# A change to a kernel

A Trainium2 kernel in raw Bass. Each change is traced through the code before it is run; then its result is given, and at the end why.

## The inputs

The reference program's inputs, by name, type and shape:

~~~text
x: float32 [16, 32, 128]
ctx_768: float32 [16, 512, 96]
L0_xattn_W_d2v: float32 [128, 96]
L0_xattn_b_d2v: float32 [128]
L0_xattn_W_img: float32 [128, 128]
L0_xattn_b_img: float32 [128]
L0_xattn_W_txt: float32 [128, 128]
L0_xattn_b_txt: float32 [128]
L0_xattn_W_att0: float32 [64, 128]
L0_xattn_b_att0: float32 [64]
L0_xattn_W_att1: float32 [64, 128]
L0_xattn_b_att1: float32 [64]
L0_xattn_W_f1: float32 [512, 256]
L0_xattn_b_f1: float32 [512]
L0_xattn_W_f2: float32 [128, 512]
L0_xattn_b_f2: float32 [128]
L0_attn_W_q: float32 [128, 128]
L0_attn_W_k: float32 [32, 128]
L0_attn_W_v: float32 [32, 128]
L0_attn_W_o: float32 [128, 128]
L0_ffn_gate_w1: float32 [128, 128]
L0_ffn_gate_b1: float32 [128]
L0_ffn_gate_w2: float32 [8, 128]
L0_ffn_gate_b2: float32 [8]
L0_ffn_W1: float32 [512, 128]
L0_ffn_b1: float32 [512]
L0_ffn_W2: float32 [128, 512]
L0_ffn_b2: float32 [128]
L0_ffn_TW1: float32 [8, 512, 128]
L0_ffn_Tb1: float32 [8, 512]
L0_ffn_TW2: float32 [8, 128, 512]
L0_ffn_Tb2: float32 [8, 128]
L1_xattn_Wq: float32 [128, 128]
L1_xattn_bq: float32 [128]
L1_xattn_Wk: float32 [96, 128]
L1_xattn_bk: float32 [128]
L1_xattn_Wv: float32 [96, 128]
L1_xattn_bv: float32 [128]
L1_xattn_Wo: float32 [128, 128]
L1_xattn_bo: float32 [128]
L1_attn_Wq: float32 [128, 128]
L1_attn_bq: float32 [128]
L1_attn_Wk: float32 [128, 128]
L1_attn_bk: float32 [128]
L1_attn_Wv: float32 [128, 128]
L1_attn_bv: float32 [128]
L1_attn_Wm: float32 [128, 128]
L1_attn_bm: float32 [128]
L1_ffn_w_freq_real: float32 [128, 128]
L1_ffn_w_freq_imag: float32 [128, 128]
L1_ffn_bias: float32 [128]
~~~

## The kernel

This version passes the check below. Parts that the changes do not touch are left out, as marked.

~~~python
import numpy as np
import concourse.bass as bass
from concourse import mybir
from contextlib import ExitStack
B, S, D = 16, 32, 128
P, DC = 512, 96
N = B * S
T = N // 128
CP = B * P
NCH = CP // 512
FF = 512
FC = FF // 128
# ... lines 13 to 15 left out
R = 4
# ... lines 17 to 34 left out
C_ID, C_COS, C_SIN = 0, 128, 192
# ... lines 36 to 43 left out
K_BK, K_BV, K_BQR = 9, 10, 11
K_Q1, K_K1, K_V1 = 15, 16, 17
K_B1, K_TB1 = 18, 22
K_END = K_TB1 + FC * E
R_TXT, R_A0, R_A1, R_F2, R_BO, R_BM, R_FB, R_B2, R_G2 = (128 * i for i in range(9))
R_BQ = R_G2 + E
R_END = R_BQ + 128
JX = 128 // E
RUN = 32
def perceiver(nc, x_in, ctx_in, wx_in, wa_in, w1_in, w2_in, const_in, cols_in, rows_in, out):
    f32, bf16, f16 = mybir.dt.float32, mybir.dt.bfloat16, mybir.dt.float16
    ALU, ACT, AX = mybir.AluOpType, mybir.ActivationFunctionType, mybir.AxisListType.X
    ctx = ExitStack()
    with ctx:
        def sb(name, shape, dt=f32):
            return ctx.enter_context(nc.sbuf_tensor(name, shape, dt))
        def sem(name):
            return ctx.enter_context(nc.semaphore(name))
        cx = sb("cx", [128, CP])
        yq = sb("yq", [128, CP])
        big = sb("big", [128, 2, CP])
        w1 = sb("w1", [128, E1 * FF])
        wa = sb("wa", [128, A_END])
        sa = sb("sa", [128, 2048 + B * R * 36])
        tern = sb("tern", [128, 2048], bf16)
        cst = sb("cst", [128, C_END])
# ... lines 70 to 77 stand in the diff
        maskb = sb("maskb", [128, 2, 128], bf16)
        noff = sb("noff", [128, 128], bf16)
        x = sb("x", [128, T, D])
        xn = sb("xn", [128, T, D])
        factors = sb("factors", [128, 128])
        tmp = sb("tmp", [128, T, D])
        fused = sb("fused", [128, T, D])
        xT = sb("xT", [128, N])
        qTs = sb("qTs", [128, N])
        bn = sb("bn", [128, T, 6])
        mv = sb("mv", [128, T, 2])
        veps = sb("veps", [128, T])
        rstd = sb("rstd", [128, T])
        mhalf = sb("mhalf", [128, T])
        sm = sb("sm", [128, 464])
        diag = sb("diag", [128, 128])
        avg = sb("avg", [128, B])
        avgq = sb("avgq", [128, B])
        avgb = sb("avgb", [128, B], bf16)
        qb = sb("qb", [128, T, D], bf16)
        qT = sb("qT", [128, N], bf16)
        csum = sb("csum", [128, B])
        meanv = sb("meanv", [128, B])
        flags = sb("flags", [128, 2], mybir.dt.int32)
        mb1 = sb("mb1", [128, FC, B])
        gsel = sb("gsel", [128, JX + 1])
        gw2 = sb("gw2", [128, E, JX])
        mix = sb("mix", [128, 512])
        lin = sb("lin", [128, 128])
        PS = ctx.enter_context(nc.psum_tensor("PS", [128, 8, 512], f32))
        w1_mix = nc.dram_tensor("w1_mix", (128, E * FF), f32, kind="Internal").ap()
        w2_mix = nc.dram_tensor("w2_mix", (128, E1 * FF), f32, kind="Internal").ap()
        gb_mix = nc.dram_tensor("gb_mix", (E1, FF + D), f32, kind="Internal").ap()
        kv_off = xT[:, 0:128]
        wx = sa[:, 0:2048]
        ft = mix[:, 256:512].rearrange("p (a b) -> p a b", a=2)
        kexp = sa[:, 0:2048].rearrange("p (h n) -> p h n", h=4)
        vexp = sa[:, 2048:].rearrange("p (b r c) -> p b r c", b=B, r=R)
        mixed_w = sa[:, 0:2 * B * 128].rearrange("p (s b n) -> p s b n", s=2, b=B)
        work = w1[:, FF:FF + 2048].rearrange("p (r n) -> p r n", r=4)
        wt = w1[:, FF + 2048:FF + 4096].rearrange("p (r n) -> p r n", r=4)
        xrep = w1[:, FF + 2048:FF + 4096]
        osum = w1[:, FF + 2048:FF + 3072].rearrange("p (v n) -> p v n", v=2)
        w2 = yq[:, 0:E1 * FF]
        flat = lambda a: a[:, :, :].rearrange("p t d -> p (t d)")
        tabs = [flat(xn), flat(tmp), flat(fused), qTs[:, :]]
        base_1 = qTs[:, :].rearrange("p (c f i) -> p c f i", c=FC, f=JX)
        mixed_2 = [a.rearrange("p (b x i) -> p b x i", b=B, x=JX) for a in (w1[:, FF:FF + 4096], sa[:, 0:4096])]
        u = yq[:, E1 * FF:E1 * FF + FC * N].rearrange("p (c n) -> p c n", c=FC)
        utok = yq[:, E1 * FF + FC * N:E1 * FF + FC * N + 512]
        gdiag = yq[:, 7680:7680 + B * JX].rearrange("p (b j) -> p b j", b=B)
        qe = yq[:, 0:4096].bitcast(f16).rearrange("p (r b n) -> p r b n", r=R, b=B)
        pt8 = yq[:, 4096:8192].rearrange("p (s n) -> p s n", s=8)
# ... lines 131 to 136 stand in the diff
        kst = big[:, :, :].rearrange("p a n -> p (a n)").bitcast(f16).rearrange("p (r n) -> p r n", r=R)
        ident = cst[:, C_ID:C_ID + 128]
        hm = cst[:, C_HM:C_HM + 4]
        rm = cst[:, C_RM:C_RM + 4]
        M_EXP0 = 19
        M_ATS, M_WB, M_SCB = 27, 28, 29
        M_V, M_G, M_SI, M_INV = 0, 20, 30, 40
        M_ABS, M_WS, M_TH, M_NTH = 50, 58, 66, 74
        M_SC = 82
        M_NMX, M_DEN, M_RD = 96, 104, 112
        M_Z4, M_RD64 = 124, 128
        M_AL, M_BE, M_ES, M_BKS, M_BQS, M_QB = 192, 193, 194, 195, 196, 200
        M_ABC = 204
        M_MX = 208
        M_HM = 224
        M_MAG, M_WA, M_G1S = 250, 251, 252
        M_SAM = 256
# ... lines 154 to 160 stand in the diff
        KEYS_IN_FF = ((10, 6), (11, 4), (12, 0), (13, 1), (14, 2), (15, 3))
# ... lines 162 to 168 stand in the diff
        N_MIX = 8 * FC
        RELAID_W1 = 16 * (2 * E + 1 + FC * FC + FC + 2)
        TAB_OF = lambda j: j % 3 if j < 8 else j % 4
        TAB_FREE = {j: 2 * (j - 3) + 2 for j in range(3, 8)} | {8: 14, 9: 16, 10: 12, 11: 16} | {j: 2 * (j - 4) + 2 for j in range(12, 16)}
        BANKS_2 = tuple((0, B, 2 * m, 2) for m in range(16))
        QUANT_POOL = ((8, 9, 10, 11, 12, 13, 14, 15), (8, 9, 10, 11, 12, 13, 14, 15), (9, 10, 11, 12, 13, 14, 15))
        QUANT_ACT = ((2, 5), (2, 6), (3, 7))
        QUANT_DVE = tuple(tuple(c for c in range(NCH) if c not in QUANT_POOL[i] + QUANT_ACT[i]) for i in range(3))
        P_BANK = (4, 6)
        PAIR_ORDER = (0, 2, 1, 3)
        MIX_BANK = (6, 7, 4, 5)
        def pt(i):
            return pt8[:, i % 12, :] if i % 12 < 8 else pt4[:, i % 12 - 8, :]
        def values_of(c, n=1):
            return cst[:, C_V0:C_V0 + VC] if c == 0 else cx[:, VC * (c - 1):VC * (c - 1 + n)]
        def pair_values(c, k, j):
            i = VC * max(c - 1, 0) + VC // 4 * k + HPAIR * j
            return cst[:, C_V0 + i:C_V0 + i + 32] if c == 0 else cx[:, i:i + 32]
        def head_queries(r, h):
            return qe[0:96, r, :, 32 * h:32 * h + 32]
        def split_queries(r):
            return qs16[0:96, r, :].rearrange("p (b q) -> p b q", q=S)
        def col(i, n=1):
            return cols[:, i:i + n]
        def row(i, n=128):
            return rows[:, i:i + n]
        def A(name, p=128):
            return wa[0:p, A_COL[name]:A_COL[name] + 128]
        def TW(name):
            c, n = X_COLS[name]
            return tern[:, c:c + n]
        names = ["ld_x", "factors", "ld_id", "ld_cnt", "ld_wf", "ld_ones", "ld_wx", "ld_wa", "ld_w1", "ld_w2", "ld_cst", "ld_cols", "ld_rows", "ld_gb", "relaid_w1", "relaid_w2", "kst_done",
                 "out_done", "consts", "casts", "wabs", "ws_ps", "ln_stats", "ln_veps", "ln_mv", "ln_rstd", "ln_out", "gm_diag", "gm_ps",
                 "ternary", "txt_q", "txt_tp", "txt_qT", "txt_ps", "fk_tok", "fk_tp", "fkT",
                 "scale_ready", "f2_scale", "vp_ev", "ft_ok", "ctx_sums", "clip_step", "flag_ok", "nan_ok", "quant_dve", "quant_act", "quant_pool", "ctx_mm", "ctx_ev",
                 "kv_off_ps", "kv_mm", "kv_ev", "sc_ps", "sc_max", "sc_exp", "sc_tp", "sc_tev", "sc_teva", "pv_ps", "pv_read",
                 "f1_in", "f1_tp", "f1_qT", "f1_ps", "f1_max", "f1_ev", "f2_qd", "f2_qa", "f2_ps", "x_up", "x_tile", "x_done", "k_plain",
                 "xt_ps", "xt_ev", "xrep_ok", "qk_ps", "q_ev", "k_evd", "k_eva", "v_ps", "v_ev", "vones", "sa_ps", "sa_sub", "sa_exp",
# ... lines 207 to 213 stand in the diff
        ld_tw = sem("ld_tw")
        ld_ctx = [sem(f"ld_ctx{i}") for i in range(8)]
        block = ctx.enter_context(nc.Block())
        def chunk(c):
            return slice(512 * c, 512 * c + 512)
        def tile(t):
            return slice(128 * t, 128 * t + 128)
        def unit(i):
            return slice(1024 * i, 1024 * i + 1024)
        def evacuated(layer, c):
            return c // 2 + 1 if layer == 0 else NCH // 2 + NCH * (layer - 1) + c + 1
        @block.sync
        def _(sp):
            sp.dma_start(x[:, :, :], x_in.rearrange("(t p) d -> p t d", p=128)).then_inc(s["ld_x"], 16)
            sp.dma_start(ident, const_in[:, C_ID:C_ID + 128]).then_inc(s["ld_id"], 16)
            sp.dma_start(cst[:, C_CNT:C_END], const_in[:, C_CNT:C_END]).then_inc(s["ld_cnt"], 16)
            sp.dma_start(wx[:, 0:X_FF], wx_in[:, 0:X_FF]).then_inc(s["ld_wx"], 16)
            w = CP // 8
            sp.dma_start(cx[DC:DC + 1, :].rearrange("p (k n) -> p k n", k=16),
                         ctx_in[DC:DC + 1, :].rearrange("p (k n) -> p k n", k=16)).then_inc(s["ld_ones"], 16)
            for i in range(8):
                sp.dma_start(cx[0:DC, i * w:(i + 1) * w], ctx_in[0:DC, i * w:(i + 1) * w]).then_inc(ld_ctx[i], 16)
            sp.dma_start(cols[:, :], cols_in).then_inc(s["ld_cols"], 16)
            sp.dma_start(wx[:, X_FF:2048], wx_in[:, X_FF:2048]).then_inc(s["ld_wf"], 16)
            sp.dma_start(cst[:, 128:C_CNT], const_in[:, 128:C_CNT]).then_inc(s["ld_cst"], 16)
            sp.dma_start(rows[:, :], rows_in[:, 0:R_END]).then_inc(s["ld_rows"], 16)
            sp.dma_start(wa[:, :], wa_in).then_inc(s["ld_wa"], 16)
            sp.dma_start(w1[:, 0:FF], w1_in[:, 0:FF]).then_inc(s["ld_w1"], 16)
# ... lines 242 to 263 left out
            def copy_keys(half):
# ... lines 265 to 267 left out
                for r in range(R):
                    for part in range(3):
                        sp.dma_start(kst[32 * part:32 * part + 32, r, c0:c0 + CP // 2],
# ... lines 271 to 279 left out
            sp.dma_start(w1[:, FF:E1 * FF], w1_mix).then_inc(ld_tw, 16)
# ... lines 281 to 284 left out
            sp.dma_start(big[96:99, :, :].rearrange("p a (k n) -> p (a k) n", n=128),
                         factors[96:99, :].unsqueeze(1).broadcast_to([3, 8 * NCH, 128])).then_inc(s["key_ones"], 16)
            for t in range(T):
                sp.wait_ge(s["x_done"], t + 1)
                sp.dma_start(out[128 * t:128 * t + 128, :], x[:, t, :]).then_inc(s["out_done"], 16)
            sp.wait_ge(s["out_done"], 16 * T)
        @block.gpsimd
        def _(pool):
            links = [0]
            def link(ins):
                links[0] += 1
                ins.then_inc(s["pool_link"], 1)
                pool.wait_ge(s["pool_link"], links[0])
            def rstd_of(n):
                for t in range(T):
                    pool.wait_ge(s["ln_veps"], T * n + t + 1)
                    pool.tensor_tensor(rstd[:, t:t + 1], veps[:, t:t + 1], mhalf[:, t:t + 1], ALU.pow)\
                        .then_inc(s["ln_rstd"], 1)
            pool.memset(mhalf[:, :], -0.5)
            link(pool.memset(sm[:, :], 0.0))
            pool.memset(s1(M_MAG), MAGIC)
            pool.memset(s1(M_QB + 2), 0.5)
            pool.memset(noff[:, :], -OFFSET)
            pool.memset(ones[:, :], 1.0).then_inc(s["consts"], 1)
            pool.memset(factors[:, :], MAX_FACTOR_PAIR).then_inc(s["factors"], 1)
            rstd_of(0)
            pool.wait_ge(s["scale_ready"], 1)
            link(pool.tensor_scalar(tmp[:, :, :], xn[:, :, :], s1(M_INV + 3), ROUND, ALU.mult, ALU.add))
# ... lines 313 to 319 stand in the diff
                pool.wait_ge(s["scale_ready"], layer + 2)
                pool.wait_ge(s["quant_dve"], sum(len(QUANT_DVE[i]) for i in range(layer + 1)))
                for c in QUANT_POOL[layer]:
                    pool.tensor_scalar(yq[0:pn, chunk(c)], src[0:pn, chunk(c)], sm[0:pn, M_INV + layer:M_INV + layer + 1],
                                       MAGIC, ALU.mult, ALU.add).then_inc(s["quant_pool"], 1)
            def value_ones(k):
                for b in range(B):
                    last = pool.tensor_copy(vexp[:, b, :, 32:36], rm.unsqueeze(1).broadcast_to([128, R, 4]))
                last.then_inc(s["vones"], 1)
            def denominator_ones(part):
                c0, n = VALUES[part][0][0], len(VALUES[part])
                pool.wait_ge(s["vp_ev"], c0 + n)
                if c0 == 0:
                    pool.memset(values_of(0).rearrange("p (j n) -> p j n", n=HPAIR)[:, :, 2 * HD:HPAIR], 1.0)\
                        .then_inc(s["v_ones"], 1)
                    c0, n = 1, n - 1
                if c0 + n == NCH:
                    pool.memset(cx[:, V_END:CP], 0.0).then_inc(s["v_ones"], 1)
                pool.memset(values_of(c0, n).rearrange("p (j n) -> p j n", n=HPAIR)[:, :, 2 * HD:HPAIR], 1.0)\
                    .then_inc(s["v_ones"], 1)
            def split_maximum(b):
                k = b % 2
                mx, scaled, rest = s1(M_MX + R * k, R), mscaled[:, k, :], mrest[:, k, :]
# ... lines 343 to 354 stand in the diff
            value_ones(0)
            rstd_of(1)
            denominator_ones(0)
            rstd_of(2)
            pool.wait_ge(s["ld_w1"], 16)
            pool.tensor_copy(base_1.rearrange("p c f i -> p c (f i)"), w1[:, 0:FF].rearrange("p (q c) -> p c q", c=FC))\
                .then_inc(s["base_ok"], 1)
            denominator_ones(1)
            pool.wait_ge(s["root_in"], 1)
            pool.tensor_tensor(s1(M_QB + 1), s1(M_QB), s1(M_QB + 2), ALU.pow).then_inc(s["root"], 1)
# ... lines 365 to 375 stand in the diff
        def _(act):
            links = [0]
            def link(ins):
                links[0] += 1
                ins.then_inc(s["act_link"], 1)
                act.wait_ge(s["act_link"], links[0])
            def affine(o, i, scale=1.0, bias=0.0, func=ACT.Identity, **kw):
                return nc.scalar.activation(o, i, func, bias=bias, scale=scale, **kw)
            act.wait_ge(s["ld_wx"], 16)
            act.wait_ge(s["consts"], 1)
            def weight_sums(n0, n1):
                for n, (c, w) in list(enumerate(X_COLS.values()))[n0:n1]:
                    last = nc.scalar.activation(big[:, int(n0 > 0), c:c + w], wx[:, c:c + w], ACT.Abs,
                                                 accum_out=s1(M_ABS + n))
                last.then_inc(s["wabs"], 1)
            weight_sums(0, 5)
            def quantise(layer, src, pn):
                act.wait_ge(s["scale_ready"], layer + 2)
                for c in QUANT_ACT[layer]:
                    affine(yq[0:pn, chunk(c)], src[0:pn, chunk(c)], scale=sm[0:pn, M_INV + layer:M_INV + layer + 1],
                           bias=sm[0:pn, M_MAG:M_MAG + 1]).then_inc(s["quant_act"], 1)
            def ctx_evacuate(layer, bias, with_sum=False, swapped=None):
                for c in range(NCH):
                    scale = s1(M_SC + layer)
                    if c >= NCH // 2 and swapped is not None:
                        scale, bias = s1(M_SCB), swapped
                    act.wait_ge(s["ctx_mm"], NCH * layer + c + 1)
                    kw = {"accum_out": avg[:, c:c + 1]} if with_sum else {}
                    affine(big[:, 0, chunk(c)], PS[:, c % 4, :], scale=scale, bias=bias, **kw)\
# ... lines 405 to 412 left out
            for i in range(NCH // 2):
                act.wait_ge(s["ctx_mm"], 2 * i + 2)
                a = 2 * (i % 3)
                affine(big[:, 0, unit(i)], PS[:, a:a + 2, :].rearrange("p a n -> p (a n)"), scale=s1(M_SC), bias=col(K_D2V))\
# ... lines 417 to 426 left out
            nc.scalar.copy(ft[:, 0, :], PS[:, 4, 0:128])
            affine(ft[:, 1, :], PS[:, 4, 128:256], scale=-1.0).then_inc(s["ft_ok"], 1)
            act.wait_ge(s["txt_tp"], 1)
            nc.scalar.copy(qT[:, :], PS[:, 6, 0:256].bitcast(bf16)).then_inc(s["txt_qT"], 1)
# ... lines 431 to 433 left out
            nc.scalar.copy(lin[:, :], PS[:, 6, 384:512]).then_inc(s["lin_ok"], 1)
            quantise(2, big[:, 0, :], 128)
            ctx_evacuate(2, col(K_ATT), swapped=s1(M_ATS))
            def key_high(c, bank):
                act.wait_ge(s["kp_ps"], c + 1)
                affine(khl[:, 0, chunk(c)], PS[:, bank, :], scale=s1(M_AL)).then_inc(s["kp_h"], 1)
            act.wait_ge(s["scales_ok"], 1)
            for j in range(2):
                act.wait_ge(s["fk_tp"], j + 1)
                affine(xT[:, :], PS[:, 7, :], scale=float(D) ** -0.5).then_inc(s["fkT"], 1)
                for n, t in enumerate(PAIR_ORDER):
# ... lines 445 to 447 left out
                    nc.scalar.activation(work[:, t, :], PS[:, t, :], ACT.Exp, bias=s1(M_NMX + t),
                                         accum_out=s1(M_DEN + t)).then_inc(s["sc_exp"], 1)
                for n in range(1, T, 2):
                    act.wait_ge(s["sc_tp"], T * j + n + 1)
                    nc.scalar.copy(wt[:, PAIR_ORDER[n], :], PS[:, 5, :]).then_inc(s["sc_teva"], 1)
# ... lines 453 to 456 left out
            nc.scalar.copy(qT[:, :], PS[:, 6, 0:256].bitcast(bf16)).then_inc(s["f1_qT"], 1)
            for fc in range(FC):
                act.wait_ge(s["f1_max"], fc + 1)
                affine(work[:, fc, :], PS[:, fc, :], scale=s1(M_SC + 5), bias=col(K_F1 + fc), func=ACT.Relu)\
# ... lines 461 to 463 left out
            for fc in (1, 3):
                act.wait_ge(s["f1_ev"], fc + 1)
                affine(wt[:, fc, :], work[:, fc, :], scale=s1(M_INV + 6), bias=s1(M_MAG)).then_inc(s["f2_qa"], 1)
            for c, bank in KEYS_IN_FF[1:]:
                key_high(c, bank)
            def context_values(part, step=None):
                for c, bank in VALUES[part] if step is None else VALUES[part][step:step + 1]:
                    act.wait_ge(s["vp_ps"], c + 1)
                    nc.scalar.copy(values_of(c).rearrange("p (j n) -> p j n", n=HPAIR)[:, :, 0:2 * HD],
                                   PS[:, bank, :].rearrange("p (j d) -> p j d", d=2 * HD)).then_inc(s["vp_ev"], 1)
            context_values(0)
            def rows_to_features(n):
                act.wait_ge(s["xt_ps"], n)
                nc.scalar.copy(xT[:, :], PS[:, 7, :]).then_inc(s["xt_ev"], 1)
            def self_attention(k):
# ... lines 479 to 481 left out
                affine(kexp[:, 2, :], mix[:, :], scale=hm[:, 2:3]).then_inc(s["k_eva"], 1)
                def head_values(half, h):
# ... lines 484 to 486 left out
                    affine(vexp[:, b0:b0 + 8, :, 8 * h:8 * h + 8], src[:, :, :, 8 * h:8 * h + 8],
                           scale=rm[:, h:h + 1]).then_inc(s["v_ev"], 1)
                def exponentials(r):
                    act.wait_ge(s["sa_sub"], R * k + r + 1)
                    nc.scalar.activation(work[:, r, :], work[:, r, :], ACT.Exp, scale=HEAD_SCALE)\
# ... lines 492 to 503 left out
                nc.scalar.copy(wt[:, 3, :], PS[:, 3, :]).then_inc(s["sa_teva"], 1)
# ... lines 505 to 513 left out
            for h in range(2):
                act.wait_ge(s["g_ps"], h + 1)
                affine(fused[:, 2 * h:2 * h + 2, :].rearrange("p t d -> p (t d)"), PS[:, h, 0:256], scale=1.0 / S,
                       bias=s1(M_G1S), func=ACT.Relu).then_inc(s["g_relu"], 1)
            def table_piece(j):
# ... lines 519 to 528 left out
                if j < 8:
                    src = w1[:, FF:E1 * FF].rearrange("p (m i c) -> p c i m", i=8, c=FC)[:, j // 2, 4 * (j % 2):4 * (j % 2) + 4, :]
                else:
                    src = w2[:, FF:E1 * FF].rearrange("p (m i) -> p i m", i=RUN)[:, 4 * (j - 8):4 * (j - 8) + 4, :]
                nc.scalar.copy(tabs[TAB_OF(j)].rearrange("p (i m) -> p i m", i=4), src).then_inc(s["tabs"], 1)
            def hidden_copy(c):
                act.wait_ge(s["h_ps"], c + 1)
                nc.scalar.copy(utok, PS[:, H_BANK, :]).then_inc(s["h_cp"], 1)
# ... lines 537 to 561 left out
            nc.scalar.activation(s1(M_EXP0), s1(M_Z4), ACT.Exp)
            for step in range(VALUES_AHEAD):
                context_values(2, step)
            rows_to_features(3)
            act.wait_ge(s["scales_ok"], 2)
            def long_queries(r):
                act.wait_ge(s["lq_ps"], r + 1)
                affine(kexp[:, r, :], PS[:, r, :], scale=s1(M_BE), bias=s1(M_BQS + r)).then_inc(s["lq_ev"], 1)
            def last_heads(r):
                act.wait_ge(s["lq_low"], r + 1)
                for h in (2, 3):
                    affine(head_queries(r, h), split_queries(r), scale=hm[0:96, h:h + 1]).then_inc(s["lq_e2"], 1)
            long_queries(0)
            long_queries(1)
            last_heads(0)
            long_queries(2)
            last_heads(1)
            long_queries(3)
            last_heads(2)
            last_heads(3)
            for step in range(VALUES_AHEAD, len(VALUES[2])):
                context_values(2, step)
            for n in range(R * B + LAG_T):
                b, r = n // R, n % R
                i = n - LAG_T
                if i >= 0:
# ... lines 588 to 599 stand in the diff
        @block.vector
        def _(dve):
            V = nc.vector
            links = [0]
            def link(ins):
                links[0] += 1
                ins.then_inc(s["dve_link"], 1)
                dve.wait_ge(s["dve_link"], links[0])
            def layer_norm(n, out_tile, done=None, product=None, stats=True):
                def tile_stats(t):
                    if product is not None:
                        dve.wait_ge(s["x_tile"], n_tiles[0] + t + 1)
                    V.bn_stats(bn[:, t, :], x[:, t, :]).then_inc(s["ln_stats"], 1)
                def tile_moments(t):
                    if stats:
                        dve.wait_ge(s["ln_stats"], n_stats[0] + t + 1)
                    V.bn_aggr(mv[:, t, :], bn[:, t, :]).then_inc(s["ln_mv"], 1)
                def tile_variance(t):
                    dve.wait_ge(s["ln_mv"], T * n + t + 1)
                    V.tensor_scalar(veps[:, t:t + 1], mv[:, t, 1:2], LN_EPS, None, ALU.add).then_inc(s["ln_veps"], 1)
                lag = 0 if product is None else 1
                for i in range(T + lag + 2):
                    if product is not None and i < T:
                        ps_sem, k, bank = product
                        dve.wait_ge(ps_sem, T * k + i + 1)
# ... lines 625 to 651 left out
            def global_scale(i, ncols, ws, meanwhile=None):
# ... lines 653 to 655 left out
                V.tensor_scalar(diag[:, :], ident, v, None, ALU.mult).then_inc(s["gm_diag"], 1)
# ... lines 657 to 666 left out
            V.tensor_scalar(diag[:, :], ident, s1(M_V), None, ALU.mult).then_inc(s["gm_diag"], 1)
# ... lines 668 to 761 left out
            def query_bound():
# ... lines 763 to 768 left out
                link(V.scalar_tensor_tensor(s1(M_ES), s1(M_BND + 4), HEAD_SCALE, s1(M_BND + 5), ALU.mult, ALU.mult))
                V.tensor_scalar(flags[:, 0:1], s1(M_ES), HD * F16_TOP ** 2, 0.99 * CLIP, ALU.mult, ALU.is_le)\
                    .then_inc(s["flag_ok"], 1)
                V.tensor_scalar(s1(M_BQS, 4), col(K_BQR, 4), s1(M_BE), None, ALU.mult)
                link(V.reciprocal(s1(M_HI), s1(M_ES)))
# ... lines 774 to 837 left out
            V.tensor_scalar(diag[:, :], ident, s1(M_V + 18), 0.0, ALU.mult, ALU.max).then_inc(s["gm_diag"], 1)
# ... lines 839 to 866 left out
            def self_attention(k):
# ... lines 868 to 877 left out
                for r in range(R):
                    dve.wait_ge(s["sa_ps"], R * k + r + 1)
                    mx = s1(M_SAM + 16 * r, 16)
                    sc = PS[:, r, :].rearrange("p (g n) -> p g n", n=S)
                    link(V.tensor_reduce(mx, sc, AX, ALU.max))
                    V.tensor_tensor(work[:, r, :].rearrange("p (g n) -> p g n", n=S), sc,
# ... lines 884 to 947 left out
                    link(V.tensor_copy(mb1[:, :, :].rearrange("p c b -> p (c b)"), PS[:, H_BANK, 0:FC * B]))
                if n % 4 == 3 and 1 <= n // 4 <= FC:
                    hidden_bias(n // 4 - 1)
            layer_norm(3, xn, s["ln_out"], (s["y_ps"], 0, Y_BANK))
            dve.wait_ge(s["ln_out"], 3 * T)
            add_bias(R_BO)
            link(V.memset(diag[:, 64:128], 0.0))
            dve.wait_ge(s["flag_ok"], 1)
            in_bounds = dve.value_load(flags[0:1, 0:1], min_val=0, max_val=1)
            for r in range(R):
                dve.wait_ge(s["lq_ev"], r + 1)
                link(V.tensor_copy(qs16[0:96, r, :], kexp[0:96, r, :]))
                V.tensor_tensor(qs16[64:96, r, :], kexp[64:96, r, :], qs16[64:96, r, :], ALU.subtract).then_inc(s["lq_low"], 1)
                dve.wait_ge(s["lq_low"], r + 1)
                for h in (0, 1):
                    V.tensor_scalar(head_queries(r, h), split_queries(r), hm[0:96, h:h + 1], None, ALU.mult)\
                        .then_inc(s["lq_e"], 1)
            def clip(i):
                sc = PS[:, S_BANK[i % 3], :]
                V.tensor_copy(mix[:, :], sc).then_inc(s["clip_step"], 1)
                dve.wait_ge(s["clip_step"], 3 * i + 1)
                V.tensor_tensor(mix[:, :], mix[:, :], mix[:, :], ALU.not_equal).then_inc(s["clip_step"], 1)
                dve.wait_ge(s["clip_step"], 3 * i + 2)
                V.tensor_reduce(diag[:, 64 + i:65 + i], mix[:, :], AX, ALU.max)
                V.tensor_scalar(sc, sc, s1(M_LO), s1(M_HI), ALU.max, ALU.min).then_inc(s["clip_step"], 1)
# ... lines 973 to 979 stand in the diff
                V.tensor_copy(osum[:, t % 2, :].rearrange("p (g b q) -> p b g q", g=4, b=4),
                              PS[:, O_BANK[t % 2], :].rearrange("p (b g q) -> p b g q", g=4, b=4))\
                    .then_inc(s["lo_cp"], 1)
            def by_tokens(t):
                return PS[:, O_BANK[t % 2], :].rearrange("p (a h r n) -> p a h r n", a=2, h=2, r=R)
            def reciprocals(t):
                dve.wait_ge(s["lo_tp"], 2 * t + 1)
                link(V.reciprocal(s1(M_NAN + 16 * t, 16).rearrange("p (g r) -> p g r", r=R),
                                  PS[:, O_BANK[t % 2], :].rearrange("p (g r n) -> p g r n", g=4, r=R)[:, :, :, 2 * HD]))
            def normalise(t):
                rd = s1(M_NAN + 16 * t, 16).rearrange("p (a h r) -> p a h r", a=2, h=2)
                o = tmp[:, t, :].rearrange("p (r a h d) -> p a h r d", r=R, a=2, h=2)
                for h in range(2):
                    V.tensor_tensor(o[:, :, h], by_tokens(t)[:, :, h, :, HD * h:HD * h + HD],
                                    rd[:, :, h].unsqueeze(3).broadcast_to([128, 2, R, HD]), ALU.mult)\
                        .then_inc(s["lo_norm"], 1)
            def to_features(t):
                dve.wait_ge(s["lo_tp"], 2 * t + 2)
                V.tensor_copy(qTs[:, tile(t)], PS[:, O_BANK[t % 2], 0:128]).then_inc(s["lo_ev"], 1)
            def long_maxima(clipped):
                for b in range(B + 2):
                    for r in range(R):
                        if b < B:
                            i = R * b + r
                            dve.wait_ge(s["ls_ps"], i + 1)
                            if clipped:
                                clip(i)
                            if r == 0 and b >= 2:
# ... lines 1008 to 1013 stand in the diff
                        if done >= 3 and done % 4 == 3 and r == 2:
                            collect(done // 4)
                        if done >= 3 and done % 4 == 0 and r in (0, 1):
                            (reciprocals, normalise)[r](done // 4 - 1)
                        if done >= 3 and done % 4 == 0 and r == 3:
                            to_features(done // 4 - 1)
            n_links = links[0]
            with dve.If(in_bounds != 0):
                long_maxima(False)
            links[0] = n_links
            with dve.If(in_bounds == 0):
                long_maxima(True)
            collect(T - 1)
            reciprocals(T - 1)
            normalise(T - 1)
            V.tensor_tensor(diag[:, 0:64], s1(M_NAN, 64), s1(M_NAN, 64), ALU.not_equal).then_inc(s["gm_diag"], 1)
            to_features(T - 1)
            dve.wait_ge(s["gm_ps"], n_gmax[0] + 1)
            link(V.tensor_reduce(s1(M_V + 1), PS[:, 7, 0:128], AX, ALU.max))
            link(V.tensor_scalar(flags[:, 1:2], s1(M_V + 1), 0.0, None, ALU.is_gt))
            dve.wait_ge(s["lo_ev"], T)
            for t in range(T):
                V.copy_predicated(qTs[:, tile(t)].rearrange("p (b q) -> p b q", q=S),
                                  flags[:, 1:2].unsqueeze(2).broadcast_to([128, 4, S]),
                                  meanv[:, 4 * t:4 * t + 4].unsqueeze(2).broadcast_to([128, 4, S]))\
# ... lines 1039 to 1050 left out
        def _(pe):
            def mm(o, lhsT, rhs, start=True, stop=True, **kw):
                return nc.tensor.matmul(o, lhsT, rhs, start=start, stop=stop, **kw)
# ... lines 1054 to 1140 left out
            for j in range(2):
                pe.wait_ge(s["fk_tok"], 2 * j + 2)
                transpose_rows(7, tmp, ident).then_inc(s["fk_tp"], 1)
# ... lines 1144 to 1146 left out
                for t in range(2):
                    if j:
                        pe.wait_ge(s["kp_l"], t + 3)
                    for b in range(4):
                        for h in range(2):
                            p0, c = 64 * (j ^ h), 128 * (t + 2 * h) + 32 * b
                            last = mm(PS[32 * b:32 * b + 32, t + 2 * h, :], xT[p0:p0 + 64, c:c + 32],
                                      big[p0:p0 + 64, 0, chunk(4 * (t + 2 * h) + b)])
                    last.then_inc(s["sc_ps"], 1)
                def transposed(n):
# ... lines 1157 to 1163 left out
                    for k in range(4):
                        last = nc.tensor.transpose(PS[:, 4 + n % 2, tile(k)], work[:, t, tile(k)], ident)
# ... lines 1166 to 1217 left out
            wt16 = w1[:, FF + 2048:FF + 4096].bitcast(f16).rearrange("p (r n two) -> p r n two", r=4, two=2)[:, :, :, 0]
# ... lines 1219 to 1243 left out
            def rows_to_features(n, src, masked=False):
                for t in range(T):
                    pe.wait_ge(s["ln_out"], T * (n - 1) + t + 1)
                    last = nc.tensor.transpose(PS[:, 7, tile(t)], src[:, t, :], ident)
# ... lines 1248 to 1251 left out
            def self_attention(k):
# ... lines 1253 to 1277 left out
                for r in range(R):
                    pe.wait_ge(s["sa_exp"], R * k + r + 1)
                    for t in range(T):
                        last = nc.tensor.transpose(PS[:, r, tile(t)], work[:, r, tile(t)], ident)
# ... lines 1282 to 1298 left out
                transpose_rows(6, tmp, ident).then_inc(s["ot_ps"], 1)
# ... lines 1300 to 1348 left out
            def hidden_features(fc):
                pe.wait_ge(s["h_cp"], fc + 1)
                for t in range(T):
                    last = nc.tensor.transpose(PS[:, H_BANK, tile(t)], utok[:, tile(t)], ident)
# ... lines 1353 to 1371 left out
                    bias_products()
                if n % 4 == 1 and 1 <= fc <= FC:
                    hidden(fc - 1)
                if n % 4 == 3 and 1 <= fc <= FC:
                    hidden_features(fc - 1)
                if n in (25, 27):
                    expert_outputs(0, (n - 25) // 2)
                if n == N_MIX - 1:
                    expert_outputs(1, 0)
            expert_outputs(1, 1)
            pe.wait_ge(s["flag_ok"], 1)
            in_bounds = pe.value_load(flags[0:1, 0:1], min_val=0, max_val=1)
            for step in range(VALUES_AHEAD):
                context_values(2, step)
            rows_to_features(3, xn)
            pe.wait_ge(s["xt_ev"], 3)
            for r in range(R):
                mm(PS[:, r, :], wa[:, A_WQR + 128 * r:A_WQR + 128 * r + 128], xT[:, :]).then_inc(s["lq_ps"], 1)
            for step in range(VALUES_AHEAD, len(VALUES[2])):
                context_values(2, step)
            def scores(i):
                b, r = i // R, i % R
                if i >= 3:
                    pe.wait_ge(s["ls_max"], i - 2)
                if b == 0:
                    pe.wait_ge(s["lq_ev"], r + 1)
# ... lines 1398 to 1418 stand in the diff
                    products(0, 96, True).then_inc(s["lt_raw"], 1)
                    pe.wait_ge(s["lt_clipped"], i + 1)
                    products(96, 99, False).then_inc(s["lt_ps"], 1)
                else:
                    products(0, 99, True).then_inc(s["lt_ps"], 1)
            def outputs(b, k):
                if b % 4 == 0 and b >= 8 and k == 0:
                    pe.wait_ge(s["lo_ev"], b // 4 - 1)
                if b == 0 and k == 0:
                    pe.wait_ge(s["vp_ev"], NCH)
                    pe.wait_ge(s["v_ones"], 5)
                if k == 0:
                    pe.wait_ge(s["lt_exp"], R * b + R)
                for a in range(2):
                    for r in range(R):
                        c = 128 * (b % 4) + 64 * a
                        last = mm(PS[32 * r:32 * r + 32, O_BANK[b // 4 % 2], c:c + 64], pair_values(b, k, 2 * r + a),
                                  pt(R * b + r)[:, 128 * k + 64 * a:128 * k + 64 * a + 64],
                                  start=(b % 4 == 0 and k == 0 and a == 0), stop=(b % 4 == 3 and k == 3 and a == 1),
                                  skip_group_check=True)
                if k == 3:
                    last.then_inc(s["lo_ps"], 1)
            def sums_to_tokens(t):
                pe.wait_ge(s["lo_cp"], t + 1)
                for g in range(4):
                    last = nc.tensor.transpose(PS[:, O_BANK[t % 2], tile(g)], osum[:, t % 2, tile(g)], ident)
                last.then_inc(s["lo_tp"], 1)
            def heads_to_features(t):
                pe.wait_ge(s["lo_norm"], 2 * t + 2)
                nc.tensor.transpose(PS[:, O_BANK[t % 2], 0:128], tmp[:, t, :], ident).then_inc(s["lo_tp"], 1)
            def long_attention(clipped):
                pe.wait_ge(s["kst_done"], 6 * R * 16)
                pe.wait_ge(s["key_ones"], 16)
                for n in range(R * B + LAG_O - 1):
                    b, r = n // R, n % R
                    if n < R * B:
                        scores(n)
                    if 0 <= n - LAG_T < R * B:
                        transposed_scores(n - LAG_T, clipped)
# ... lines 1458 to 1465 stand in the diff
                    if done >= 3 and done % 4 == 0 and r == 2:
                        heads_to_features(done // 4 - 1)
            with pe.If(in_bounds == 0):
                long_attention(True)
            with pe.If(in_bounds != 0):
                long_attention(False)
            sums_to_tokens(T - 1)
            spread_max()
            heads_to_features(T - 1)
            for t in range(T):
                pe.wait_ge(s["nan_ok"], t + 1)
                mm(PS[:, t, 0:128], qTs[:, tile(t)], A("wo")).then_inc(s["wo_ps"], 1)
            rows_to_features(4, xn, True)
            self_attention(1)
            rows_to_features(5, xn)
            pe.wait_ge(s["xt_ev"], 5)
            for t in range(T):
                mm(PS[:, t, 0:128], xT[:, tile(t)], lin[:, :]).then_inc(s["fin_ps"], 1)
def _constants():
    c = np.zeros((128, C_END), np.float32)
    p = np.arange(128)
    c[:, C_ID:C_ID + 128] = np.eye(128)
    theta = (1.0 / 10000.0 ** (np.arange(64, dtype=np.float32) / 64)).astype(np.float32)
    ang = (p % S).astype(np.float32)[:, None] * theta[None, :]
    c[:, C_COS:C_COS + 64] = np.cos(ang)
# ... lines 1491 to 1505 left out
def kernel(**inputs):
# ... lines 1507 to 1513 left out
        return np.repeat(w.reshape(R, 1, HD, D), 4, axis=1).reshape(D, D).T
# ... lines 1515 to 1524 left out
    w1 = np.concatenate([v[F0 + "W1"][None], v[F0 + "TW1"]]).transpose(2, 0, 1).reshape(D, E1 * FF)
# ... lines 1526 to 1539 left out
    arrays = {
        "x_in": v["x"].reshape(N, D), "ctx_in": np.concatenate([v["ctx_768"].reshape(CP, DC).T, np.ones((1, CP), np.float32)]), "wx_in": wx, "wa_in": wa,
        "w1_in": w1, "w2_in": w2, "const_in": _constants(), "cols_in": cols, "rows_in": np.tile(row[None], (128, 1)),
# ... lines 1543 to 1549 left out
~~~

## The check

Each version is built for the chip and then run in the instruction-level simulator with its race detector on. The run must end, and the outputs must be finite and agree with the reference within bounds. A version can fail by a data race, a semaphore race, a deadlock, NaN or inf, wrong values, a read of memory that it has not written, or a refusal by the build. The simulator fills memory that was never written with NaN and refuses most reads of bytes that still belong to an earlier tile.

## Change 1, to the kernel above

~~~diff
--- before.py
+++ after.py
@@ -70,8 +70,6 @@
         cols = sb("cols", [128, K_END])
         rows = sb("rows", [128, R_END])
         ones = sb("ones", [128, 128])
-        identh = sb("identh", [128, 128], f16)
-        mparts = sb("mparts", [128, 2, R, 3], f16)
         mrest = sb("mrest", [128, 2, R])
         mscaled = sb("mscaled", [128, 2, R])
         identb = sb("identb", [128, 128], bf16)
@@ -131,6 +129,8 @@
         pt4 = w1[:, FF:FF + 2048].rearrange("p (s n) -> p s n", s=4)
         gb = tern[:, :].bitcast(f32)[0:E1, 0:FF + D]
         gx = mix[0:E1, :]
+        mparts = w1[:, 0:128].bitcast(f16).rearrange("p (k r m) -> p k r m", k=2, r=R)
+        mrows = w1[:, 128:256].bitcast(f16).rearrange("p (k r q) -> p k r q", k=2, r=R)
         qs16 = tern[:, :].bitcast(f16).rearrange("p (r n) -> p r n", r=R)
         y16 = yq[:, :].bitcast(f16).rearrange("p (n two) -> p n two", two=2)[:, :, 0]
         khl = yq[:, :].bitcast(f16).rearrange("p (two n) -> p two n", two=2)
@@ -154,7 +154,7 @@
         M_BND = 320
         M_LO, M_HI = M_BND + 6, M_BND + 7
         M_NAN = 336
-        S_BANK, ST_BANK, M_BANK, O_BANK = (0, 1, 2), (3, 4), 7, (5, 6)
+        S_BANK, ST_BANK, O_BANK = (0, 1, 2), (3, 4, 7), (5, 6)
         def s1(i, n=1):
             return sm[:, i:i + n]
         KEYS_AFTER_ROUND = (((2, 2), (3, 3)), ((6, 2), (7, 3), (8, 4), (9, 5)))
@@ -162,7 +162,7 @@
         VALUES = (tuple((c, (6, 4, 5)[c % 3]) for c in range(6)),
                   tuple((c, (5, 4, 6)[c % 3]) for c in range(6, 11)),
                   ((11, 0), (12, 1), (13, 2), (14, 4), (15, 5)))
-        LAG_T, LAG_O, ROWS_AT = 8, 13, 2
+        LAG_T, LAG_O = 8, 13
         COLLECT_LAG = 4
         VALUES_AHEAD = 3
         RING, H_BANK, Y_BANK = 3, 3, 4
@@ -207,7 +207,7 @@
                  "sa_tp", "sa_tevd", "sa_teva", "sa_pv", "sa_o", "ot_ps", "ot_ev", "wo_ps",
                  "g_ps", "g_relu", "g_x", "g_all_ps", "g_diag", "tabs", "base_ok", "mw_ps", "mw_ev", "h_ps", "h_cp", "h_tp", "u_pre", "u_act", "y_ps",
                  "kp_ps", "kp_h", "kp_l", "vp_ps", "bound_in", "bound_ps", "scales_ok", "root_in", "root",
-                 "lq_ps", "lq_ev", "lq_low", "lq_e", "lq_e2", "key_ones", "ls_ps", "ls_max", "ls_parts", "ls_rows_ps", "ls_rows", "lt_raw", "lt_clipped",
+                 "lq_ps", "lq_ev", "lq_low", "lq_e", "lq_e2", "key_ones", "ls_ps", "ls_max", "ls_parts", "ls_rows_tp", "ls_rows", "lt_raw", "lt_clipped",
                  "lt_ps", "lt_exp", "lo_ps", "lo_cp", "lo_tp", "lo_norm", "lo_ev", "v_ones",
                  "ft_ps", "lin_ps", "lin_ok", "fin_ps", "dve_link", "act_link", "pool_link"]
         s = {n: sem(n) for n in names}
@@ -313,7 +313,6 @@
             pool.tensor_scalar(qb[:, :, :], tmp[:, :, :], ROUND, None, ALU.subtract).then_inc(s["txt_q"], 1)
             pool.wait_ge(s["ld_cst"], 16)
             pool.tensor_copy(identb[:, :], ident)
-            pool.tensor_copy(identh[:, :], ident)
             pool.tensor_copy(maskb[:, :, :], cst[:, C_MK0:C_MK0 + 256].rearrange("p (a b) -> p a b", a=2))\
                 .then_inc(s["casts"], 1)
             def quantise(layer, src, pn):
@@ -343,12 +342,17 @@
                 high, mid, low = (mparts[:, k, :, m] for m in range(3))
                 pool.wait_ge(s["ls_max"], R * b + R)
                 if b >= 2:
-                    pool.wait_ge(s["ls_rows_ps"], b - 1)
+                    pool.wait_ge(s["ls_rows_tp"], b - 1)
                 link(pool.tensor_scalar(scaled, mx, 1.0 / MAX_FACTOR, None, ALU.mult))
                 link(pool.tensor_copy(high, scaled))
                 link(pool.tensor_tensor(rest, scaled, high, ALU.subtract))
                 link(pool.tensor_copy(mid, rest))
                 pool.tensor_tensor(low, rest, mid, ALU.subtract).then_inc(s["ls_parts"], 1)
+            def maxima_rows(b):
+                pool.wait_ge(s["ls_rows_tp"], b + 1)
+                for h in range(4):
+                    last = pool.tensor_copy(qe[96:99, :, b, 32 * h:32 * h + 32], mrows[32 * h:32 * h + 3, b % 2, :, :])
+                last.then_inc(s["ls_rows"], 1)
             quantise(0, cx, DC)
             quantise(1, big[:, 0, :], 128)
             quantise(2, big[:, 0, :], 128)
@@ -365,11 +369,11 @@
             rstd_of(3)
             pool.wait_ge(s["y_ps"], T)
             value_ones(1)
-            for b in range(2):
+            for b in range(B):
                 split_maximum(b)
-            denominator_ones(2)
-            for b in range(2, B):
-                split_maximum(b)
+                if b == 0:
+                    denominator_ones(2)
+                maxima_rows(b)
             rstd_of(4)
             rstd_of(5)
         @block.scalar
@@ -588,12 +592,8 @@
                     act.wait_ge(s["lt_ps"], i + 1)
                     if i >= 12:
                         act.wait_ge(s["lo_ps"], i // R - 2)
-                    nc.scalar.activation(pt(i), PS[:, ST_BANK[i % 2], :], ACT.Exp, scale=s1(M_ES))\
+                    nc.scalar.activation(pt(i), PS[:, ST_BANK[i % 3], :], ACT.Exp, scale=s1(M_ES))\
                         .then_inc(s["lt_exp"], 1)
-                if r == ROWS_AT and 1 <= b <= B:
-                    act.wait_ge(s["ls_rows_ps"], b)
-                    nc.scalar.copy(qe[96:99, :, b - 1, :], PS[96:99, M_BANK, :].rearrange("p (r n) -> p r n", r=R))\
-                        .then_inc(s["ls_rows"], 1)
             rows_to_features(4)
             self_attention(1)
             rows_to_features(5)
@@ -973,7 +973,7 @@
                 dve.wait_ge(s["clip_step"], 3 * i + 3)
             def clip_transposed(i):
                 dve.wait_ge(s["lt_raw"], i + 1)
-                sc = PS[:, ST_BANK[i % 2], :]
+                sc = PS[:, ST_BANK[i % 3], :]
                 V.tensor_scalar(sc, sc, s1(M_LO), s1(M_HI), ALU.max, ALU.min).then_inc(s["lt_clipped"], 1)
             def collect(t):
                 dve.wait_ge(s["lo_ps"], 4 * t + 4)
@@ -1008,6 +1008,12 @@
                                 dve.wait_ge(s["ls_parts"], b - 1)
                             V.tensor_reduce(s1(M_MX + i % 8), PS[:, S_BANK[i % 3], :], AX, ALU.max, negate=True)\
                                 .then_inc(s["ls_max"], 1)
+                        if r == 1 and 1 <= b <= B:
+                            dve.wait_ge(s["ls_parts"], b)
+                            if b >= 3:
+                                dve.wait_ge(s["ls_rows"], b - 2)
+                            V.transpose(mrows[:, (b - 1) % 2, :, :].rearrange("p r q -> p (r q)"),
+                                        mparts[:, (b - 1) % 2, :, :].rearrange("p r m -> p (r m)")).then_inc(s["ls_rows_tp"], 1)
                         if clipped and 0 <= R * b + r - LAG_T < R * B:
                             clip_transposed(R * b + r - LAG_T)
                         done = b - COLLECT_LAG
@@ -1398,21 +1404,14 @@
                     pe.wait_ge(s["lq_e"], 2 * r + 2)
                     pe.wait_ge(s["lq_e2"], 2 * r + 2)
                 mm(PS[:, S_BANK[i % 3], :], qe[0:96, r, b, :], kst[0:96, r, chunk(b)]).then_inc(s["ls_ps"], 1)
-            def maxima_rows(b):
-                pe.wait_ge(s["ls_parts"], b + 1)
-                if b >= 1:
-                    pe.wait_ge(s["ls_rows"], b)
-                for r in range(R):
-                    last = mm(PS[96:99, M_BANK, tile(r)], mparts[:, b % 2, r, :], identh[:, :])
-                last.then_inc(s["ls_rows_ps"], 1)
             def transposed_scores(i, clipped):
                 b, r = i // R, i % R
                 pe.wait_ge(s["ls_rows"], b + 1)
-                if i >= 2:
-                    pe.wait_ge(s["lt_exp"], i - 1)
+                if i >= 3:
+                    pe.wait_ge(s["lt_exp"], i - 2)
                 def products(p0, p1, start):
                     for k in range(4):
-                        last = mm(PS[:, ST_BANK[i % 2], tile(k)], kst[p0:p1, r, 512 * b + 128 * k:512 * b + 128 * k + 128],
+                        last = mm(PS[:, ST_BANK[i % 3], tile(k)], kst[p0:p1, r, 512 * b + 128 * k:512 * b + 128 * k + 128],
                                   qe[p0:p1, r, b, :], start=start and k == 0, skip_group_check=True)
                     return last
                 if clipped:
@@ -1458,8 +1457,6 @@
                     if n % 2 and n >= LAG_O:
                         for i in (n - LAG_O, n - LAG_O + 1):
                             outputs(i // 4, i % 4)
-                    if r == ROWS_AT and 1 <= b <= B:
-                        maxima_rows(b - 1)
                     done = b - COLLECT_LAG
                     if done >= 3 and done % 4 == 3 and r == 3:
                         sums_to_tokens(done // 4)
~~~

### Trace

1. Hunks in order.
   - `identh` and the standalone `mparts` tensor go.
   - `mparts` becomes the f16 view of `w1[:, 0:128]`, shape [128, 2, 4, 32]. `mrows` is the same view of `w1[:, 128:256]`.
   - `M_BANK` goes, and `ST_BANK` becomes (3, 4, 7).
   - `ROWS_AT` goes.
   - `ls_rows_ps` is renamed `ls_rows_tp`.
   - The Pool cast into `identh` goes.
   - `split_maximum` waits on `ls_rows_tp`, and a Pool `maxima_rows(b)` writes `qe[96:99]`.
   - The Pool loop interleaves the two, with `denominator_ones(2)` inside trip 0.
   - ScalarE uses `i % 3` and loses its row copy.
   - VectorE `clip_transposed` uses `i % 3`, and a `V.transpose` comes at r == 1.
   - PE loses `maxima_rows` and its call, and waits `lt_exp` with distance 3.

2. Shapes. `w1[:, 0:128]` in f32 is 256 f16 elements, which is 2·4·32. `high, mid, low` are `mparts[:, k, :, m]`, [128, 4], matching `rest` and `scaled`. The transpose operands are [128, 128] f16, contiguous. Both dimensions divide by 32, as the Trainium skill requires for the VectorE transpose (32×32 blocks only).

3. Is a blockwise transpose enough? Element [32h+q, 32r+m] goes to [32h+m, 32r+q], so `mrows[32h+m, k, r, q]` equals `mparts[32h+q, k, r, m]`. The copy takes `mrows[32h:32h+3, b%2, :, :]`, [3, 4, 32], into `qe[96:99, :, b, 32h:32h+32]`, also [3, 4, 32]. The score matmul put query n = 32h+q on partition n. The removed product with the identity gave row 96+m, column n = part m of query n. The values are the same for h = 0 and for h = 3.

4. Operands of the new instructions. The VectorE transpose has one SBUF input, so the two-input quadrant hazard does not arise. The Pool copies are SBUF to SBUF, with no PSUM operand. Inputs start at 0, 32, 64, 96 and the output at 96, all quadrant starts with 3 partitions. Input and output quadrants differ for h < 3; no printed builder rule settles that form, but every operand's partitions come from dim 0.

5. Who else uses `w1[:, 0:256]` words? `work`, `wt`, `osum`, `pt4`, `mixed_2[0]` and the reload from `w1_mix` all start at column FF = 512 or later. The base load fills 0:512, and the printed reader is the Pool copy into `base_1`. That copy is earlier on the queue that writes `mparts`, and a linked wait of Pool stands between the two. VectorE's first `mrows` write follows `ls_parts` ≥ 1, raised later on that queue after linked waits. Any PE reader in left-out expert lines precedes `ls_ps`, hence `ls_max`, hence Pool. Lines left out might hold another reader; none is printed.

6. Are `mparts` columns 3 to 31 written? `split_maximum` writes only m = 0, 1, 2, while the transpose reads all 32. The remaining bytes come from `sp.dma_start(w1[:, 0:FF], w1_in[:, 0:FF])`. Pool waited `ld_w1` ≥ 16 before any split, and VectorE waits `ls_parts`, so they are written and ordered.

7. What do those bytes mean as f16? They are halves of f32 weights. Even columns are low mantissa halves, so some patterns very likely have an all-ones exponent, that is inf or NaN. They land in `mrows` partitions 32h+3 to 32h+31. The copies take only 32h to 32h+2, so none reaches `qe`, a matmul or an output. A check that rejects a non-finite value in any intermediate result could still object. The printed lines do not show such a check on a transpose. This stays open as a risk, with no value consequence.

8. `mparts` slots. Trip b = 0: Pool waits `ls_max` ≥ 4 and writes slot 0. VectorE at b = 1, r = 1 waits `ls_parts` ≥ 1, transposes, and raises `ls_rows_tp` to 1. Trip b = 2 rewrites slot 0 after `ls_rows_tp` ≥ 1, and `maxima_rows(1)` already waited for 2. High and mid are linked before low, whose increment VectorE awaits.

9. `mrows` slots. At b = 3, VectorE writes slot 0 for index 2 after `ls_rows` ≥ 1, so index 0 has been copied. At b = 9 index 8 waits for 7, so index 6 is out. At b = 16 index 15 waits for 14, covering index 13. `range(B + 2)` reaches b = 16, where the `b < B` block is skipped but the transpose is not. The total is 16 transposes.

10. `ls_rows` is raised only by the fourth Pool copy. Do the first three land before it? The Trainium skill gives GpSimd strict FIFO per Q7 core, while cores may run apart. The output partitions 96 to 98 belong to core 6 in all four copies. That gives the order if the work goes by output partition, which the skill does not spell out for shifted operands. The passing `value_ones` likewise signals on its last copy, though without shifts.

11. `qe[96:99]` reuse. Earlier `w2` reads by ScalarE and VectorE precede `ls_ps`. Pool also waits `y_ps` ≥ T and `ls_max` ≥ 4. Head writes touch rows 0:96 only. PE reads rows 96:99 after `pe.wait_ge(s["ls_rows"], b + 1)`.

12. `denominator_ones(2)` now starts after `ls_max` 4 instead of 8. Its own wait is `vp_ev` ≥ 16, and ScalarE finishes `context_values(2)` before its long loop, with PE products issued earlier too. It cannot block on rows. PE still waits `v_ones` ≥ 5.

13. Deadlock. PE at n = 8 waits `ls_rows` ≥ 1. That needs VectorE at i = 5, which needs `scores(5)`, already issued. PE at n = 68 waits for 16: VectorE index 15 runs at b = 16, r = 1, and in the clipped arm the newest raw product awaited before it is i = 56, issued at n = 64. The transpose stands before `clip_transposed(57)`. At a middle trip, n = 36 needs `ls_rows` 8, supplied by VectorE at i = 33, whose previous clip is i = 24, issued at n = 32. No cycle forms.

14. Banks. i = 3 reuses bank 3 after `lt_exp` ≥ 1; i = 63 waits 61, so exp 60 has read bank 3. Bank 7 is first written at i = 2, after PE waited `xt_ev` ≥ 3 for ScalarE's read. Its last use is i = 62. `spread_max` serves `gm_diag`, which VectorE raises after `collect(T - 1)`; its `lo_ps` ≥ 16 rests on `lt_exp` 64. Banks 0–2 and 5, 6 stay apart. Writer, clipper and reader all use `i % 3`.

15. Removed waits. ScalarE's `ls_rows_ps` wait guarded only its removed copy. PE's `ls_parts` wait guarded the removed matmul, and VectorE now holds that wait. `casts` still increments, on the `maskb` copy.

16. Weighing. No race, cycle or wrong index appears. The riskiest new access is the transpose over f16 views of leftover weights. It is closed for memory state by `pool.wait_ge(s["ld_w1"], 16)` and for values by the `32 * h:32 * h + 3` slice. A strict intermediate finiteness check (E) is the main residual, then Pool's shifted copies. The forecast is a pass.

Verdict before the run: it passes the check (chance of passing: 69 in 100).

### Result

The version produced NaN or inf.

~~~text
NonfiniteError: w1 has 229 nan elements, 1.397705078125%
~~~

## Trying a fix

Step 7 found this fault and left it open as a risk. The 229 NaN, 1.397705078125%, are out of 16384 elements, one [128, 128] f16 slot of `mparts` inside `w1`. Pool must zero the columns `split_maximum` never writes, after `base_1` has been read.

~~~diff
--- before.py
+++ after.py
@@ -369,4 +369,5 @@
             rstd_of(3)
             pool.wait_ge(s["y_ps"], T)
+            link(pool.memset(w1[:, 0:128], 0.0))
             value_ones(1)
             for b in range(B):
~~~

The memset covers both `mparts` slots, and `link` completes it before the first part is written. Later splits rewrite only m = 0, 1, 2, so every transpose reads parts and zeros, and `mrows` is filled by the transposes alone. The new write could race with a left-out reader of `w1[:, 0:128]`, but the wait on `y_ps` likely puts the expert readers before it. The shifted Pool copies, perhaps never reached in the failed run, remain the larger risk. Chance of passing: 83 in 100.

The patched version failed with a data race.

~~~text
RaceCondition: Serialization hazard (Pool instruction with Q7 core 6 writing SBUF partitions 96-111 then Pool instruction with Q7 core 0 writing SBUF partitions 96-111): the earlier instruction is Pool instruction #100 and engine Pool is only synchronized with Pool instructions through #98 when the current instruction issues; two Q7 cores both reading, or both writing, the same 16 SBUF partitions at the same time can corrupt data and hang the Pool engine (seen on trn2 hardware). Make the Pool engine wait for the earlier instruction's completion before it issues the current one.
Earlier instruction:
I-325 :  PL Memset out=[dt.float32@cx_set+5456:[[8192, 128], [17, 160]]] mode=Const constant=1065353216  update:S[v_ones]++1
Current instruction:
[cut]
~~~

### A second try, on top of the first

The NaN refusal no longer shows; a race that it hid does. Instruction #100 is the `cx` memset with `v_ones`, the last write of `denominator_ones(2)`. It spans 128 partitions, so core 6 writes 96-111. The current instruction is cut; it is likely the first copy of `maxima_rows(0)`, whose output starts at 96, so core 0 writes there. Pool is synchronized only through #98; the wait on `ls_rows_tp` likely covers up to the split, before the two memsets. Trip 0's order set it off. A wait for all 5 counts of `v_ones` (2, 1, 2) closes it without moving the memsets. The same slip follows every `maxima_rows(b)`: the next split, or `rstd_of(4)`, uses all cores while core 0 may still serve higher partitions. Pool must wait there for `ls_rows`.

~~~diff
--- before.py
+++ after.py
@@ -354,4 +354,5 @@
                     last = pool.tensor_copy(qe[96:99, :, b, 32 * h:32 * h + 32], mrows[32 * h:32 * h + 3, b % 2, :, :])
                 last.then_inc(s["ls_rows"], 1)
+                pool.wait_ge(s["ls_rows"], b + 1)
             quantise(0, cx, DC)
             quantise(1, big[:, 0, :], 128)
@@ -375,4 +376,5 @@
                 if b == 0:
                     denominator_ones(2)
+                    pool.wait_ge(s["v_ones"], 5)
                 maxima_rows(b)
             rstd_of(4)
~~~

Both waits count only increments that Pool has already issued, so neither adds a cycle. The four copies all run on core 0, and the wait after the fourth separates them from the next full-width instruction. For b ≥ 1 the wait on `ls_rows_tp` already follows `ls_parts` of the same split. The remaining risk is that the checker wants each of the first three copies awaited by itself, or that a later fault was hidden. Chance of passing: 84 in 100.

The patched version passed the check.

The pass confirms the memset and both waits together, in the simulator and not on a chip. They cure both faults; no run tested the `ls_rows` wait alone. Try 2 was wrong about `rstd_of(4)`: its wait on `ln_veps` already follows `collect(T - 1)`, whose `lo_ps` count rests on PE's wait for the 16th `ls_rows`, so only the splits needed the `ls_rows` wait. Try 1's "after `base_1` has been read" is wrong: the copy fills `base_1` and reads `w1`. Neither "must" holds: another ordered engine could zero, and linked copies could order. Try 1's placement rests on left-out lines. Try 2 infers the current instruction from a cut message; the printed order fits it, with two memsets after the split's last write and the copies next.

## Why change 1 failed

Two rules decide the case. The first is the check's own: it lists "NaN or inf" as a failure, and the first message shows it applied to an intermediate tensor. Before the change `mparts` was its own [128, 2, R, 3] tensor, and every element that the matmul read had been written by `split_maximum`.

The second is that Pool instructions in program order are not ordered across the Q7 cores, as the Trainium skill's GPSIMD Engine Reference states. Cores are counted from the operand's start partition, so a copy into `qe[96:99]` runs on core 0, in partitions that a full-width instruction gives to core 6. Before the change ScalarE wrote those rows, and the printed instructions of Pool's long loop all started at partition 0.

On a chip the stale NaNs would not reach a result, because only `mrows[32 * h:32 * h + 3, ...]` is read. The hazard between cores is real on trn2. The chip case was not run.

The trace in hindsight. Step 7 saw that some stale patterns would very likely be inf or NaN and was right that no printed line shows a check on a transpose; the message settles it. An estimate was available before the run: with roughly uniform low halves, 14 stale even columns in 32, each with 1 chance in 32 of an all-ones exponent, give about 224 bad elements in a slot of 16384. Only whether the check looks there was open.

Step 6 was right that the bytes were written and ordered, but that answers only the unwritten-memory question.

Step 10 was wrong to name core 6: with 3 partitions each, inputs starting at 32h and outputs at 96, core 0 serves all four copies. Their order then follows from the per-core FIFO, and the patched version passed with one increment on the last copy. Step 10 asked only about order among the copies, and step 12 only whether `denominator_ones(2)` could block. Neither compared the copies with the full-width instructions around them, where the second fault lay.

Step 16 named the finiteness check and then the shifted copies as the residuals, which were the right places. Its "No race" was wrong, and so was its forecast of a pass.

To carry over. When a partly written buffer is laid over leftover data of another dtype and an instruction reads beyond the written part, work out what the leftover bits mean in the new dtype. Under a check that rejects NaN on the way, this decides the result even if no consumer uses those elements. When a Pool operand starts at a partition other than 0, count its cores from that start. Where, in another Pool instruction before or after it, a different core uses the same 16 partitions in the same way (both reading, or both writing), put a wait or an explicit drain between the two unless they are already ordered.
